# A change to a kernel

A Trainium2 kernel in Tile. Each change is traced through the code before it is run; then its result is given, and at the end why.

## The inputs

The reference program's inputs, by name, type and shape:

~~~text
L0_attn_x: float32 [16, 1024, 256]
L0_attn_ln_gamma: float32 [256]
L0_attn_ln_beta: float32 [256]
L0_attn_Wq: float32 [256, 256]
L0_attn_bq: float32 [256]
L0_attn_Wk: float32 [256, 256]
L0_attn_bk: float32 [256]
L0_attn_Wv: float32 [256, 256]
L0_attn_bv: float32 [256]
L0_attn_Wo: float32 [256, 256]
L0_attn_bo: float32 [256]
L0_ffn_combine_weights: float32 [2048, 8]
L0_ffn_top_idx: int32 [512, 8]
L0_ffn_W1: float32 [8, 256, 1024]
L0_ffn_b1: float32 [8, 1024]
L0_ffn_W2: float32 [8, 1024, 256]
L0_ffn_b2: float32 [8, 256]
L0_c: float32 [16, 256]
L0_wmod: float32 [256, 1536]
~~~

## The kernel

This version passes the check below. Parts that the changes do not touch are left out, as marked.

~~~python
from contextlib import ExitStack
import numpy as np
import concourse.bass as bass
import concourse.tile as tile
from concourse import mybir
from concourse.bass import ts
from concourse.masks import make_identity
from concourse._compat import with_exitstack
F32 = mybir.dt.float32
BF16 = mybir.dt.bfloat16
F32R = mybir.dt.float32r
I32 = mybir.dt.int32
# ... lines 13 to 15 left out
P = 128
# ... lines 17 to 46 left out
):
    nc = tc.nc
    B, L, D = x.shape
    H = 16
    DH = D // H
    KC = D // P
    NT = L // P
    GH = 4
    NG = H // GH
    W = 32
    QC = 512
    QW = 256
    NC = L // QC
    TC = QC // P
    scale = 1.0 / float(np.sqrt(DH))
    const = ctx.enter_context(tc.tile_pool(name="const", bufs=1))
    dram = ctx.enter_context(tc.tile_pool(name="dram", bufs=1, space=bass.MemoryType.DRAM))
    ident = const.tile([P, P], F32, name="ident")
    make_identity(nc, ident)
    eps = const.tile([P, NT], F32, name="eps")
    nc.vector.memset(eps, EPS)
    mhalf = const.tile([P, NT], F32, name="mhalf")
    nc.vector.memset(mhalf, -0.5)
    C, E = top_idx.shape
    NCT = C // P
    N = combine.shape[0]
    shift = L.bit_length() - 1
    assert L == 1 << shift
# ... lines 75 to 83 left out
            out_offset=None,
            in_=table,
            in_offset=bass.IndirectOffsetOnAxis(ap=index, axis=0),
        )
    mod_a = dram.tile([B, 3 * D], F32, name="mod_a")
    mod_b = dram.tile([B, 2 * D], F32, name="mod_b")
    mod_g = dram.tile([B, D], F32, name="mod_g")
    mod_c = dram.tile([B, 3 * D], F32, name="mod_c")
# ... lines 92 to 105 stand in the diff
    NF = FF // P
    def big_tile(shape, name):
        return big.tile(shape, F32, name=name, tag="x")
    def weights_1(e):
        X[e]["w1"] = big_tile([P, KC, FF], f"w1_{e}")
        nc.sync.dma_start(out=X[e]["w1"], in_=W1[e].rearrange("(k p) f -> p k f", p=P))
    def weights_2(e):
        X[e]["w2"] = big_tile([P, NF, D], f"w2_{e}")
        nc.sync.dma_start(out=X[e]["w2"], in_=W2[e].rearrange("(k p) d -> p k d", p=P))
    def first_mod():
        X[0]["mod"] = big_tile([P, NCT, 2 * D], "modg_0")
    def rows_mod(e, t):
        gather(X[e]["mod"][:, t, :], mod_b[:, :], bidx[:, t, e : e + 1])
    with ExitStack() as actx:
        wts = actx.enter_context(tc.tile_pool(name="wts", bufs=1))
        ps_s = actx.enter_context(tc.tile_pool(name="ps_s", bufs=6, space=bass.MemoryType.PSUM))
        ps_1 = actx.enter_context(tc.tile_pool(name="ps_1", bufs=1, space=bass.MemoryType.PSUM))
        two = actx.enter_context(tc.tile_pool(name="two", bufs=2))
        wk = actx.enter_context(tc.tile_pool(name="wk", bufs=2))
        S = [dict() for _ in range(B)]
        def load_x(b):
            S[b]["x"] = big_tile([P, NT, D], f"x_{b}")
            for half in range(NC):
                nc.sync.dma_start(
                    out=S[b]["x"][:, ts(half, TC), :],
                    in_=x[b, ts(half, QC), :].rearrange("(t p) d -> p t d", p=P),
                )
        def load_mod(b):
            S[b]["mod"] = two.tile([P, 3, D], F32, name=f"mod_{b}", tag="mod", bufs=4)
            nc.sync.dma_start(
                out=S[b]["mod"].rearrange("p a d -> p (a d)"),
# ... lines 137 to 141 left out
        def spare(tag, name):
            return wk.tile([P, QC], F32, name=name, tag=tag)
        c_sb = wts.tile([P, KC, B], F32, name="c_sb")
        sg = wts.tile([P, KC, B], F32, name="sg")
        wm = [wk.tile([P, GH, QC], F32, name=f"wm{k}", tag="p", bufs=3) for k in range(KC)]
        wm = [t.rearrange("p g q -> p (g q)") for t in wm]
        mod = wk.tile([P, GH, QC], F32, name="mod", tag="p", bufs=3).rearrange("p g q -> p (g q)")
# ... lines 149 to 151 left out
        wo_sb = wts.tile([P, KC, D], F32, name="wo_sb")
# ... lines 153 to 156 left out
        cosT = wts.tile([P, L], F32, name="cosT")
        sinT = wts.tile([P, L], F32, name="sinT")
# ... lines 159 to 163 left out
        def modulation(half):
# ... lines 165 to 167 left out
            for n in range(2):
                ps = ps_s.tile([P, QC], F32, name=f"pmod{half}_{n}", tag="s")
# ... lines 170 to 178 left out
            sc, g = m3[:, D : 2 * D], m3[:, 2 * D : 3 * D]
# ... lines 180 to 193 left out
        def tables():
            for dst, tab, o in ((cosT, tabs[0], 0), (sinT, tabs[1], 1)):
                for c in range(NC):
                    wide = spare("rot10", f"wide_{o}_{c}").rearrange("p (t q) -> p t q", q=P)
# ... lines 198 to 216 left out
        def indices():
            nc.sync.dma_start(out=idx, in_=top_idx.rearrange("(t p) e -> p t e", p=P))
            nc.vector.tensor_single_scalar(bidx, idx, shift, ALU.arith_shift_right)
            nc.vector.tensor_scalar_min(widx, idx, float(N - 1))
            nc.vector.tensor_copy(idxf, idx)
            ptok = ps_1.tile([NCT * E, P], F32, name="ptok", tag="misc")
            nc.tensor.transpose(ptok, idxf.rearrange("p t e -> p (t e)"), ident)
            tok = wts.tile([NCT * E, P], F32, name="tok")
            nc.scalar.copy(tok, ptok)
            nc.sync.dma_start(out=tok_d[:, :], in_=tok)
        v_tiles = [
            wts.tile([P, NT, H * VW + W - VW], F32, name=f"v_pad{n}", tag=f"v_pad{n}") for n in range(2)
# ... lines 229 to 233 left out
        ops_d = [dram.tile([2, H, DH, L], F32, name=f"ops{n}", tag=f"ops{n}") for n in range(2)]
        def constants():
            nc.gpsimd.memset(dmask, 0.0)
            nc.gpsimd.affine_select(
# ... lines 238 to 242 left out
                pattern=[[-1, P]],
                channel_multiplier=1,
            )
            one = spare("rot11", "one")[:GH, :]
            nc.vector.memset(one, 1.0)
            for n in range(RING):
                nc.vector.memset(q_ring[n], 0.0)
                nc.gpsimd.memset(k_ring[n], 0.0)
                nc.sync.dma_start(
                    out=k_ring[n][DH::W, :].rearrange("h (c t) -> h c t", c=NC),
                    in_=one[:, None, :].to_broadcast([GH, NC, QC]),
                )
            for t in v_tiles:
                nc.gpsimd.memset(t, 0.0)
                nc.vector.memset(
# ... lines 258 to 264 stand in the diff
            def stat(of, i):
                if i == 0:
# ... lines 267 to 280 stand in the diff
                if u == 0:
                    mine["n"] = wk.tile([P, TC], F32, name=f"nmr_{of}_{b}_{half}", tag="nmr")
                    nc.vector.scalar_tensor_tensor(mine["n"], mine["mean"], -1.0, mine["r"], ALU.mult, ALU.mult)
                h = s["h", half]
                for i in (2 * u, 2 * u + 1):
                    nc.scalar.activation(
                        h[:, i, :],
                        s["x"][:, half * TC + i, :] if of == "x" else h[:, i, :],
                        AF.Identity,
                        bias=mine["n"][:, i : i + 1],
                        scale=mine["r"][:, i : i + 1],
                    )
            def row(n):
                return (bo_bc[:, None, :] if n is None else s["mod"][:, n : n + 1, :]).to_broadcast([P, 2, D])
            def turn(u, n, op):
                h = s["h", half][:, ts(u, 2), :]
                passes.tensor_tensor(h, h, row(n), op)
            def rest(u, n, op):
                if n is None and u == 0 and b > 0:
                    mine["rest"] = wk.tile([P, TC, D], F32, name=f"r_{b}_{half}", tag="r", bufs=1)
                elif n is None and u == 0:
                    if half == 0:
                        s["rest"] = big_tile([P, NT, D], "r_0")
                    mine["rest"] = s["rest"][:, ts(half, TC), :]
                r = mine["rest"][:, ts(u, 2), :]
                (passes if n is None else nc.gpsimd).tensor_tensor(r, s["h", half][:, ts(u, 2), :] if n is None else r, row(n), op)
# ... lines 307 to 312 stand in the diff
                + [("v", lambda u=u: norm("x", u)) for u in range(2)]
                + [("g", lambda u=u: turn(u, 1, ALU.mult)) for u in range(2)]
                + [("g", lambda u=u: turn(u, 0, ALU.add)) for u in range(2)]
                + [("v", lambda i=i: stat("h", i)) for i in range(TC)]
                + [("g", lambda: whole("h"))]
                + [("g", lambda u=u: rest(u, None, ALU.add)) for u in range(2)]
                + [("v", lambda u=u: norm("h", u)) for u in range(2)]
                + [("g", lambda u=u: rest(u, 2, ALU.mult)) for u in range(2)]
                + [("g", lambda u=u: onto(u)) for u in range(2)]
            )
        def step_xT(b, half, k):
            s = S[b]
            if k == 0:
                s["xnT", half] = wk.tile([P, KC, QC], F32, name=f"xnT_{b}_{half}", tag="xnT")
# ... lines 327 to 329 left out
            else:
                pt = ps_1.tile([P, TC, P], F32, name=f"ptx_{b}_{half}_{k}", tag="misc")
            for i in range(TC):
                nc.tensor.transpose(pt[:, i, :], s["h", half][:, i, ts(k, P)], ident)
            nc.scalar.activation(
                s["xnT", half][:, k, :],
                pt.rearrange("p t q -> p (t q)"),
                AF.Identity,
# ... lines 338 to 343 stand in the diff
            if b == 0:
                ps = ps_s.tile([P, QC], F32, name=f"pqk_{b}_{half}_{n}_{e}_{u}", tag="s")[:, :QW]
            else:
                ps = ps_1.tile([P, QW], F32, name=f"pqk_{b}_{half}_{n}_{e}_{u}", tag="misc")
            for k in range(KC):
# ... lines 349 to 370 stand in the diff
            pv = ps_1.tile([P, D], F32, name=f"pv_{b}_{t}", tag="misc")
            for k in range(KC):
                nc.tensor.matmul(
                    pv,
                    lhsT=S[b]["xnT", t // TC][:, k, ts(t % TC, P)],
                    rhs=wv_sb[:, k, :],
                    start=(k == 0),
                    stop=(k == KC - 1),
                )
            nc.scalar.copy(
                v_tiles[b % 2][:, t, 0 : H * VW].rearrange("p (h c) -> p h c", c=VW)[:, :, 0:DH],
                pv.rearrange("p (h d) -> p h d", d=DH),
            )
        def prepare(b):
            return (
                [[lambda half=half, k=k: step_xT(b, half, k) for k in range(KC)] for half in range(NC)],
                [
                    [
# ... lines 389 to 391 left out
                        for u in range(QC // QW)
                    ]
                    for half in range(NC)
                ],
                [[lambda half=half, n=n: step_rot(b, half, n) for n in range(2)] for half in range(NC)],
                [lambda t=t: step_v(b, t) for t in range(NT)],
            )
        def slot(b, G):
            return (b * NG + G) % RING
        def operands(b, G, half=None):
            cols = slice(0, L) if half is None else ts(half, QC)
            for n, ring in enumerate((q_ring, k_ring)):
                dst = ring[slot(b, G)]
                for h in range(GH):
                    nc.sync.dma_start(
                        out=dst[W * h : W * h + DH, cols], in_=ops_d[b % 2][n, G * GH + h, :, cols]
                    )
                if n == 0 and (b, G) != (0, 0):
                    zero = dmask[:GH, None, 0:QW].to_broadcast([GH, L // QW, QW])
                    nc.sync.dma_start(out=dst[DH::W, :].rearrange("h (c t) -> h c t", t=QW), in_=zero)
# ... lines 412 to 434 stand in the diff
                        return
                    masked = wk.tile([P, QC], F32, name=f"masked_{b}_{G}_{i}_{h}", tag="masked", bufs=1)
                    nc.vector.tensor_tensor_reduce(
                        out=masked[:, 0:w],
                        in0=sc[:, 0:w],
                        in1=dmask[:, QC - w : QC],
                        scale=-1.0,
                        scalar=mt[half][:, 0, h, i % TC : i % TC + 1] if c else -NEG,
                        op0=ALU.add,
                        op1=ALU.min,
                        accum_out=dst,
                    )
                return product, rest
            def place(half):
                n = GH * TC
                pt = ps_1.tile([n, P], F32, name=f"pm_{b}_{G}_{half}", tag="misc")
                nc.tensor.transpose(pt, mt[half][:, half].rearrange("p h t -> p (h t)"), ident)
                mr = wk.tile([n, P], F32, name=f"mr_{b}_{G}_{half}", tag="mr")
                nc.scalar.copy(mr, pt)
# ... lines 454 to 511 stand in the diff
                oT = wk.tile([P, QC], F32, name=f"oT_{b}_{G}_{c}", tag="oT")
                nc.scalar.copy(oT, acc[c])
                def turn():
                    pt = ps_1.tile([P, TC, P], F32, name=f"po_{b}_{G}_{c}", tag="misc")
                    for k in range(TC):
# ... lines 517 to 534 stand in the diff
                if b + 1 == B:
                    pt = ps_s.tile([P, QC], F32, name=f"pn_{b}_{c}_{k}", tag="s").rearrange("p (t q) -> p t q", q=P)
                else:
                    pt = ps_1.tile([P, TC, P], F32, name=f"pn_{b}_{c}_{k}", tag="misc")
                for i in range(TC):
                    nc.tensor.transpose(pt[:, i, :], s["o", c][:, i, ts(k, P)], ident)
                nc.scalar.copy(oTs[c][:, k, :], pt.rearrange("p t q -> p (t q)"))
            def out_(c, t):
                t0 = c * TC + t
                if b + 1 == B:
                    po = ps_s.tile([P, QC], F32, name=f"pw_{b}_{t0}", tag="s")[:, :D]
                else:
                    po = ps_1.tile([P, D], F32, name=f"pw_{b}_{t0}", tag="misc")
                for k in range(KC):
# ... lines 549 to 564 stand in the diff
                        )
                if t % 2 == 0 or (b, c) == (B - 1, NC - 1):
                    return
                nc.gpsimd.tensor_tensor(y, y, s["x"][:, t0 - 1 : t0 + 1, :], ALU.add)
                for dst in (rows, out):
                    nc.sync.dma_start(
                        out=dst[b * L + (t0 - 1) * P : b * L + (t0 + 1) * P, :].rearrange("(t p) d -> p t d", p=P),
                        in_=y,
                    )
# ... lines 574 to 582 stand in the diff
                want = -(-len(items) * (at - first + 1) // (last - first - 3))
                count = {"v": 0, "g": 0}
                while n < min(want, len(items)):
                    kind, item = items[n]
                    if kind == "v" and (count["g"] or count["v"] == 2) or kind == "g" and room[at] <= 0:
                        break
                    room[at] -= kind == "g"
                    count[kind] += 1
# ... lines 591 to 603 stand in the diff
        with tc.manual_schedule(engines=ORDERED | {ET.SP}):
            nc.sync.dma_start(out=c_sb, in_=cT.rearrange("(k p) b -> p k b", p=P))
            load_wm(0)
            load_x(0)
            raw = [spare("rot00", f"raw{n}").rearrange("p (k n) -> p k n", k=KC) for n in range(2)]
            tabs = [
                spare("rot01", f"tab{n}")[:, : NT * DH].rearrange("p (t d) -> p t d", d=DH) for n in range(2)
            ]
            for n, src in enumerate((Wq, Wk)):
                nc.scalar.dma_start(out=raw[n], in_=src.rearrange("(k p) n -> p k n", p=P))
            for n, src in enumerate((rope_cos, rope_sin)):
                nc.scalar.dma_start(out=tabs[n], in_=src)
            nc.scalar.activation(sg, c_sb, AF.Sigmoid)
            nc.scalar.dma_start(out=wo_sb, in_=Wo.rearrange("(k p) n -> p k n", p=P))
            nc.scalar.dma_start(out=bvc, in_=bv.rearrange("(k p) -> p k", p=P))
            nc.scalar.dma_start(out=bo_bc, in_=bo.partition_broadcast(P))
            for n, src in enumerate((bq, bk)):
# ... lines 621 to 625 left out
            hs = [steps_h(0, half) for half in range(NC)]
            turns, turned, rots, vs = prep[0]
            do(hs[0][:5])
            modulation(0)
            load_mod(0)
            do(hs[1][:5])
# ... lines 632 to 635 left out
            do(hs[0][5:7] + hs[1][5:7])
            tables()
            output_bias()
            do(hs[0][7:11] + hs[0][16:18] + hs[1][7:11] + hs[0][11:16] + hs[0][18:20])
            do(turns[0])
# ... lines 641 to 644 left out
            do(hs[1][16:18] + hs[1][11:16] + hs[1][18:20])
            for half in range(NC):
                if half:
                    do(turns[1])
                for n in range(2):
                    do(turned[half][4 * n : 4 * n + 4] + rots[half][n : n + 1])
                operands(0, 0, half)
            units, place = maxima(0, 0)
            def own(n):
                product, rest = units[n]
# ... lines 655 to 673 stand in the diff
            do(prep[1][0][0][:1])
        actx.enter_context(tc.manual_schedule(engines=ORDERED))
        for b in range(B):
            at0 = b * NG * NS
            at = lambda n, items: extra[at0 + n].extend(items)
            w = [at0 + n for n in wide]
            t = [at0 + n for n in narrow]
            each(prep[b][3][NT - 2 :], w[0:2])
# ... lines 682 to 727 stand in the diff
                    lambda e=e, t=t: gather(cw[:, e, t, :], combine[:, :], widx[:, t, e : e + 1])
                )
        behind = None
        for b in range(B):
            for G in range(NG):
# ... lines 733 to 771 stand in the diff
    fc = ctx.enter_context(tc.tile_pool(name="fc", bufs=1))
    fw = ctx.enter_context(tc.tile_pool(name="fw", bufs=2))
    fk = ctx.enter_context(tc.tile_pool(name="fk", bufs=2))
    fps = ctx.enter_context(tc.tile_pool(name="fps", bufs=2, space=bass.MemoryType.PSUM))
    ctx.enter_context(tc.manual_schedule(engines=ORDERED))
    fx = ctx.enter_context(tc.tile_pool(name="fx", bufs=4))
    b1_sb = fc.tile([P, E, NF], F32, name="b1_sb")
    tokb = fc.tile([P, NCT, E, P], F32, name="tokb")
    times = fc.tile([P, E, NCT], F32, name="times")
    mv = fc.tile([P, E, NCT, 2], F32, name="fmv")
    rstd = fc.tile([P, E, NCT], F32, name="frstd")
# ... lines 783 to 785 left out
    def rows_gate(e):
        X[e]["gate"] = fw.tile([P, NCT, D], F32, name=f"gate_{e}", tag="gate")
        for t in range(NCT):
            gather(X[e]["gate"][:, t, :], mod_g[:, :], bidx[:, t, e : e + 1])
    def rows_x(e):
        X[e]["x"] = fx.tile([P, NCT, D], F32, name=f"xg_{e}", tag="xg")
        for t in range(NCT):
            gather(X[e]["x"][:, t, :], rows[:, :], idx[:, t, e : e + 1])
    ALL = range(NCT)
    def stats(e, at=ALL):
        st = fk.tile([P, NCT, 6], F32, name=f"fst_{e}_{at[0]}", tag="fst")
        for t in at:
            nc.vector.bn_stats(st[:, t, :], X[e]["x"][:, t, :])
        for t in at:
            nc.vector.bn_aggr(mv[:, e, t, :], st[:, t, :])
    def powers(e, at=ALL):
        r = rstd[:, e, at[0] : at[-1] + 1]
        nc.gpsimd.tensor_tensor(r, mv[:, e, at[0] : at[-1] + 1, 1], eps[:, : len(at)], ALU.add)
        nc.gpsimd.tensor_tensor(r, r, mhalf[:, : len(at)], ALU.pow)
    def hidden(e, at=ALL):
        s = X[e]
        if at[0] == 0:
            s["hn"] = fk.tile([P, NCT, D], F32, name=f"hn_{e}", tag="hn")
        for t in at:
            nc.vector.tensor_scalar(
                s["hn"][:, t, :], s["x"][:, t, :], mv[:, e, t, 0:1], rstd[:, e, t : t + 1], ALU.subtract, ALU.mult
# ... lines 812 to 814 left out
        nc.vector.tensor_tensor(hn, hn, s["mod"][:, part, D : 2 * D], ALU.mult)
        nc.vector.tensor_tensor(hn, hn, s["mod"][:, part, 0:D], ALU.add)
    def turned(e, at=ALL):
# ... lines 818 to 821 left out
        for k in range(KC):
# ... lines 823 to 825 left out
            copy = nc.vector.tensor_copy if e else nc.scalar.copy
            copy(s["hT"][:, k, at[0] * P : (at[-1] + 1) * P], s["pt"][k][:, part, :].rearrange("p t q -> p (t q)"))
    def first(e):
# ... lines 829 to 847 left out
    def second(e):
        s = X[e]
        y = fk.tile([P, NCT, D], F32, name=f"fy_{e}", tag="fy")
        for t in range(NCT):
            po = fps.tile([P, D], F32, name=f"fo_{e}_{t}", tag="fo")
            for f in range(NF):
                nc.tensor.matmul(
                    po, lhsT=s["gT"][:, f, ts(t, P)], rhs=s["w2"][:, f, :], start=(f == 0), stop=(f == NF - 1)
# ... lines 856 to 881 left out
    for at in halves:
        stats(0, at)
        powers(0, at)
    for at in halves:
# ... lines 886 to 928 left out
def laid_out(inputs):
    a = {k: np.asarray(v) for k, v in inputs.items()}
    _, L, D = a["L0_attn_x"].shape
    E, FF = a["L0_ffn_b1"].shape
# ... lines 933 to 955 left out
def build(arrays):
    import concourse.bacc as bacc
    nc = bacc.Bacc("TRN2", target_bir_lowering=False, num_devices=1)
    args = [
        nc.dram_tensor(n, v.shape, mybir.dt.from_np(v.dtype), kind="ExternalInput").ap()
        for n, v in arrays.items()
    ]
    B, L, D = arrays["in_x_dram"].shape
    args.append(nc.dram_tensor("out_0_dram", (B * L, D), F32, kind="ExternalOutput").ap())
# ... lines 965 to 972 left out
~~~

## The check

Each version is built for the chip and then run in the instruction-level simulator with its race detector on. The run must end, and the outputs must be finite and agree with the reference within bounds. A version can fail by a data race, a semaphore race, a deadlock, NaN or inf, wrong values, a read of memory that it has not written, or a refusal by the build. The simulator fills memory that was never written with NaN and refuses most reads of bytes that still belong to an earlier tile. Tile gives a tile its slot at its first write; tiles of one tag take their slots in the order in which the code first writes them, while other ready work may be reordered; a deadlock over slots is found when the kernel is built.

## Change 1, to the kernel above

~~~diff
--- before.py
+++ after.py
@@ -92,14 +92,18 @@
     rows = dram.tile([B * L, D], F32, name="rows")
     VW = DH + 1
     HD = DH // 2
-    blocks = [(c, j) for c in range(NC) for j in range((c + 1) * TC)]
+    blocks = [[(c, j)] for c in range(NC) for j in range((c + 1) * TC)]
+    MAX_BLOCKS = (
+        [[(i, 0)] for i in range(TC - 1, -1, -1)]
+        + [[(i, 0)] for i in range(TC, NT)]
+        + [[(i, 1)] for i in range(NT - 1, TC - 1, -1)]
+    )
+    for units in (blocks, MAX_BLOCKS):
+        for last in (NC * TC + TC - 1, TC - 1):
+            units[last - 1] += units.pop(last)
     NS = len(blocks)
-    mid = TC
-    MAX_BLOCKS = (
-        [(i, 0) for i in range(TC - 1, -1, -1)]
-        + [(i, 0) for i in range(TC, NT)]
-        + [(i, 1) for i in range(NT - 1, TC - 1, -1)]
-    )
+    mid = TC - 1
+    PAIRS = mid - 1, NS - 1
     big = ctx.enter_context(tc.tile_pool(name="big", bufs=4))
     X = [dict() for _ in range(E)]
     FF = W1.shape[2]
@@ -258,7 +262,7 @@
                     t[:, :, 0 : H * VW].rearrange("p t (h c) -> p t h c", c=VW)[:, :, :, DH : DH + 1], 1.0
                 )
         max_d = [dram.tile([NC, GH, QC], F32, name=f"max{n}", tag=f"max{n}") for n in range(2)]
-        def steps_h(b, half):
+        def steps_h(b, half, named=False):
             s = S[b]
             mine = {}
             passes = nc.vector if (b, half) == (0, 0) else nc.gpsimd
@@ -267,14 +271,18 @@
                     mine["st"] = wk.tile([P, TC, 6], F32, name=f"st_{of}_{b}_{half}", tag="st")
                 src = s["x"][:, half * TC + i, :] if of == "x" else s["h", half][:, i, :]
                 nc.vector.bn_stats(mine["st"][:, i, :], src)
+            def moments(of):
+                mine["mv"] = wk.tile([P, TC, 2], F32, name=f"mv_{of}_{b}_{half}", tag="mv")
+                for i in range(TC):
+                    nc.vector.bn_aggr(mine["mv"][:, i, :], mine["st"][:, i, :])
+                mine["mean"] = mine["mv"][:, :, 0]
+            def power(of):
+                mine["r"] = wk.tile([P, TC], F32, name=f"rstd_{of}_{b}_{half}", tag="rstd")
+                nc.gpsimd.tensor_tensor(mine["r"], mine["mv"][:, :, 1], eps[:, :TC], ALU.add)
+                nc.gpsimd.tensor_tensor(mine["r"], mine["r"], mhalf[:, :TC], ALU.pow)
             def whole(of):
-                mv = wk.tile([P, TC, 2], F32, name=f"mv_{of}_{b}_{half}", tag="mv")
-                for i in range(TC):
-                    nc.vector.bn_aggr(mv[:, i, :], mine["st"][:, i, :])
-                mine["r"] = wk.tile([P, TC], F32, name=f"rstd_{of}_{b}_{half}", tag="rstd")
-                mine["mean"] = mv[:, :, 0]
-                nc.gpsimd.tensor_tensor(mine["r"], mv[:, :, 1], eps[:, :TC], ALU.add)
-                nc.gpsimd.tensor_tensor(mine["r"], mine["r"], mhalf[:, :TC], ALU.pow)
+                moments(of)
+                power(of)
             def norm(of, u):
                 if of == "x" and u == 0:
                     s["h", half] = wk.tile([P, TC, D], F32, name=f"h_{b}_{half}", tag="h")
@@ -307,6 +315,20 @@
             def onto(u):
                 xh = s["x"][:, half * TC + 2 * u : half * TC + 2 * u + 2, :]
                 nc.gpsimd.tensor_tensor(xh, xh, mine["rest"][:, ts(u, 2), :], ALU.add)
+            if named:
+                pieces = {f"{of}{i}": lambda of=of, i=i: stat(of, i) for of in "xh" for i in range(TC)}
+                for of in "xh":
+                    pieces[of + " moments"] = lambda of=of: moments(of)
+                    pieces[of + " power"] = lambda of=of: power(of)
+                for u in range(2):
+                    pieces[f"x norm{u}"] = lambda u=u: norm("x", u)
+                    pieces[f"scale{u}"] = lambda u=u: turn(u, 1, ALU.mult)
+                    pieces[f"shift{u}"] = lambda u=u: turn(u, 0, ALU.add)
+                    pieces[f"bias{u}"] = lambda u=u: rest(u, None, ALU.add)
+                    pieces[f"h norm{u}"] = lambda u=u: norm("h", u)
+                    pieces[f"gate{u}"] = lambda u=u: rest(u, 2, ALU.mult)
+                    pieces[f"onto{u}"] = lambda u=u: onto(u)
+                return pieces
             return (
                 [("v", lambda i=i: stat("x", i)) for i in range(TC)]
                 + [("g", lambda: whole("x"))]
@@ -338,6 +360,11 @@
                 bias=bet[:, k : k + 1],
                 scale=gam[:, k : k + 1],
             )
+        between = []
+        defer = [False]
+        def drain():
+            while between:
+                between.pop(0)()
         def step_qk(b, half, n, e, u):
             s = S[b]
             xt = s["xnT", half]
@@ -349,22 +376,25 @@
                 nc.tensor.matmul(
                     ps, lhsT=wqk[:, k, n, e, :], rhs=xt[:, k, ts(u, QW)], start=(k == 0), stop=(k == KC - 1)
                 )
-            for f, tab in enumerate((cosT, sinT)):
+            def times(f, tab):
                 if u == 0:
-                    s["rot", e, f] = wk.tile([P, QC], F32, name=f"rot_{b}_{half}_{n}_{e}_{f}", tag=f"rot{e}{f}")
+                    s["rot", half, n, e, f] = wk.tile([P, QC], F32, name=f"rot_{b}_{half}_{n}_{e}_{f}", tag=f"rot{e}{f}")
                 nc.vector.scalar_tensor_tensor(
-                    s["rot", e, f][:, ts(u, QW)],
+                    s["rot", half, n, e, f][:, ts(u, QW)],
                     ps,
                     bcol[:, n, e : e + 1],
                     tab[:, half * QC + u * QW : half * QC + (u + 1) * QW],
                     ALU.add,
                     ALU.mult,
                 )
+            between.extend([lambda: times(0, cosT), lambda: times(1, sinT)])
+            if not defer[0]:
+                drain()
         def step_rot(b, half, n):
             s = S[b]
-            first, second = s["rot", 0, 0], s["rot", 0, 1]
-            nc.gpsimd.tensor_tensor(first, first, s["rot", 1, 1], ALU.subtract)
-            nc.gpsimd.tensor_tensor(second, second, s["rot", 1, 0], ALU.add)
+            first, second = s["rot", half, n, 0, 0], s["rot", half, n, 0, 1]
+            nc.gpsimd.tensor_tensor(first, first, s["rot", half, n, 1, 1], ALU.subtract)
+            nc.gpsimd.tensor_tensor(second, second, s["rot", half, n, 1, 0], ALU.add)
             for o, t in ((0, first), (HD, second)):
                 nc.sync.dma_start(out=ops_d[b % 2][n, :, o : o + HD, ts(half, QC)], in_=t)
         def step_v(b, t):
@@ -412,23 +442,30 @@
         def maxima(b, G):
             mt = {}
             q, k = q_ring[slot(b, G)], k_ring[slot(b, G)]
-            def block(i, c):
-                half = i // TC
+            def unit(parts):
+                half = parts[0][0] // TC
                 if half not in mt:
                     mt[half] = wk.tile([P, half + 1, GH, TC], F32, name=f"mt_{b}_{G}_{half}", tag=f"mt{half}")
-                w = min(QC, (i + 1) * P - c * QC)
+                w = [min(QC, (i + 1) * P - c * QC) for i, c in parts]
                 def product(h):
+                    i, c = parts[0]
                     sc = ps_s.tile([P, QC], F32, name=f"m_{b}_{G}_{i}_{c}_{h}", tag="s")
                     rows = slice(W * h, W * (h + 1))
-                    nc.tensor.matmul(
-                        sc[:, 0:w],
-                        lhsT=q[rows, ts(i, P)],
-                        rhs=k[rows, c * QC : c * QC + w],
-                        start=True,
-                        stop=True,
-                    )
+                    for n, (i, c) in enumerate(parts):
+                        nc.tensor.matmul(
+                            sc[:, sum(w[:n]) : sum(w[: n + 1])],
+                            lhsT=q[rows, ts(i, P)],
+                            rhs=k[rows, c * QC : c * QC + w[n]],
+                            start=True,
+                            stop=True,
+                        )
                     return sc
                 def rest(h, sc):
+                    for n, (i, c) in enumerate(parts):
+                        least(h, i, c, w[n], sc[:, sum(w[:n]) : sum(w[: n + 1])])
+                        if between and (n or len(parts) == 1):
+                            between.pop(0)()
+                def least(h, i, c, w, sc):
                     dst = mt[half][:, c, h, i % TC : i % TC + 1]
                     if c < half:
                         nc.vector.tensor_reduce(dst, sc[:, 0:w], AX.X, ALU.max, negate=True)
@@ -454,58 +491,67 @@
                 d = max_d[G % 2]
                 nc.sync.dma_start(out=d[half].rearrange("h (t p) -> (h t) p", p=P), in_=mr)
                 nc.sync.dma_start(out=q[DH::W, ts(half, QC)], in_=d[half])
-            units = [block(*u) for u in MAX_BLOCKS]
+            units = [unit(u) for u in MAX_BLOCKS]
             return units, place
         def attend(b, G):
             s = S[b]
             acc, ps = {}, {}
             q, k = q_ring[slot(b, G)], k_ring[slot(b, G)]
-            def scores(c, j):
-                q0 = max(c * QC, j * P)
-                w = (c + 1) * QC - q0
+            def spans(parts):
+                o = 0
+                for c, j in parts:
+                    q0 = max(c * QC, j * P)
+                    w = (c + 1) * QC - q0
+                    yield c, j, q0 - c * QC, o, o + w
+                    o += w
+            def scores(parts):
+                places = list(spans(parts))
+                c, j = parts[0]
+                end = places[-1][-1]
                 def product(h):
                     sc = ps_s.tile([P, QC], F32, name=f"s_{b}_{G}_{c}_{j}_{h}", tag="s")
                     rows = slice(W * h, W * (h + 1))
-                    nc.tensor.matmul(
-                        sc[:, 0:w],
-                        lhsT=k[rows, ts(j, P)],
-                        rhs=q[rows, q0 : q0 + w],
-                        start=True,
-                        stop=True,
-                    )
+                    for c_, j_, q0, o, e in places:
+                        nc.tensor.matmul(
+                            sc[:, o:e],
+                            lhsT=k[rows, ts(j_, P)],
+                            rhs=q[rows, c_ * QC + q0 : (c_ + 1) * QC],
+                            start=True,
+                            stop=True,
+                        )
                     return sc
                 def rest(h, sc):
                     if h == 0:
                         ps[c, j] = wk.tile([P, GH, QC], F32, name=f"p_{b}_{G}_{c}_{j}", tag="p", bufs=3)
                     p = ps[c, j]
-                    nc.scalar.activation(p[:, h, 0:w], sc[:, 0:w], AF.Exp, scale=scale)
-                    if h == GH - 1 and j * P >= c * QC:
+                    nc.scalar.activation(p[:, h, 0:end], sc[:, 0:end], AF.Exp, scale=scale)
+                    if h % 2 == 1 and j * P >= c * QC:
+                        mine = p[:, h - 1 : h + 1, :].rearrange("p h (n w) -> p h n w", n=2)[:, :, : len(parts), 0:P]
                         nc.gpsimd.affine_select(
-                            out=p[:, :, 0:P],
-                            in_=p[:, :, 0:P],
+                            out=mine,
+                            in_=mine,
                             compare_op=ALU.is_ge,
                             fill=0.0,
                             base=0,
-                            pattern=[[0, GH], [1, P]],
+                            pattern=[[0, 2], [0, len(parts)], [1, P]],
                             channel_multiplier=-1,
                         )
                 return product, rest
-            def values(c, j):
+            def values(parts):
                 v = v_tiles[b % 2]
-                q0 = max(c * QC, j * P)
-                w = (c + 1) * QC - q0
-                last = (c + 1) * TC - 1
-                if j == 0:
-                    acc[c] = ps_1.tile([P, QC], F32, name=f"o_{b}_{G}_{c}", tag="acc")
-                for g in range(GH):
-                    h = G * GH + g
-                    nc.tensor.matmul(
-                        acc[c][W * g : W * (g + 1), QC - w : QC],
-                        lhsT=v[:, j, h * VW : h * VW + W],
-                        rhs=ps[c, j][:, g, 0:w],
-                        start=(j == 0),
-                        stop=(j == last),
-                    )
+                p = ps[parts[0]]
+                for c, j, q0, o, e in spans(parts):
+                    if j == 0:
+                        acc[c] = ps_1.tile([P, QC], F32, name=f"o_{b}_{G}_{c}", tag="acc")
+                    for g in range(GH):
+                        h = G * GH + g
+                        nc.tensor.matmul(
+                            acc[c][W * g : W * (g + 1), q0:QC],
+                            lhsT=v[:, j, h * VW : h * VW + W],
+                            rhs=p[:, g, o:e],
+                            start=(j == 0),
+                            stop=(j == (c + 1) * TC - 1),
+                        )
             def finish(c):
                 if G == 0:
                     s["o", c] = wk.tile([P, TC, D], F32, name=f"o_{b}_{c}", tag=f"o{c}")
@@ -517,18 +563,22 @@
                         nc.tensor.transpose(pt[:, k, :], oT[:, ts(k, P)], ident)
                     p4 = pt.rearrange("p t (g c) -> p t g c", c=W)
                     rden = wk.tile([P, TC, GH], F32, name=f"rden_{b}_{G}_{c}", tag="rden")
-                    nc.vector.reciprocal(rden, p4[:, :, :, DH])
-                    nc.vector.tensor_tensor(
-                        s["o", c][:, :, G * GH * DH : (G + 1) * GH * DH].rearrange("p t (g d) -> p t g d", d=DH),
-                        p4[:, :, :, 0:DH],
-                        rden[:, :, :, None].to_broadcast([P, TC, GH, DH]),
-                        ALU.mult,
-                    )
+                    def divided():
+                        nc.vector.tensor_tensor(
+                            s["o", c][:, :, G * GH * DH : (G + 1) * GH * DH].rearrange("p t (g d) -> p t g d", d=DH),
+                            p4[:, :, :, 0:DH],
+                            rden[:, :, :, None].to_broadcast([P, TC, GH, DH]),
+                            ALU.mult,
+                        )
+                    between.extend([lambda: nc.vector.reciprocal(rden, p4[:, :, :, DH]), divided])
                 return turn
             return scores, values, finish
         def project(b):
             s = S[b]
             oTs = {}
+            def gated():
+                s["wo"] = wk.tile([P, KC, D], F32, name=f"wo_{b}", tag="wo", bufs=1)
+                nc.gpsimd.tensor_tensor(s["wo"], wo_sb, s["mod"][:, 2:3, :].to_broadcast([P, KC, D]), ALU.mult)
             def turn(c, k):
                 if k == 0:
                     oTs[c] = wk.tile([P, KC, QC], F32, name=f"onT_{b}_{c}", tag="onT")
@@ -549,16 +599,18 @@
                     nc.tensor.matmul(
                         po,
                         lhsT=oTs[c][:, k, ts(t, P)],
-                        rhs=wo_sb[:, k, :],
+                        rhs=s["wo"][:, k, :],
                         start=(k == 0),
                         stop=(k == KC - 1),
                     )
                 if t % 2 == 0:
                     s["y"] = wk.tile([P, 2, D], F32, name=f"y_{b}_{t0}", tag="y")
                 y = s["y"]
-                nc.vector.tensor_tensor(y[:, t % 2, :], po, s["mod"][:, 2, :], ALU.mult)
                 if (b, c) == (B - 1, NC - 1):
-                    nc.vector.tensor_tensor(y[:, t % 2, :], y[:, t % 2, :], s["x"][:, t0, :], ALU.add)
+                    nc.vector.tensor_tensor(y[:, t % 2, :], po, s["x"][:, t0, :], ALU.add)
+                else:
+                    nc.scalar.copy(y[:, t % 2, :], po)
+                if (b, c) == (B - 1, NC - 1):
                     for dst in (rows, out):
                         nc.sync.dma_start(
                             out=dst[b * L + t0 * P : b * L + (t0 + 1) * P, :], in_=y[:, t % 2, :]
@@ -574,9 +626,9 @@
             return [
                 ([lambda c=c, k=k: turn(c, k) for k in range(KC)], [lambda c=c, t=t: out_(c, t) for t in range(TC)])
                 for c in range(NC)
-            ]
+            ], gated
         extra = [[] for _ in range((B + 1) * NG * NS)]
-        room = [1, 1, 0, 3, 3, 3, 3, 2, 2, 1, 0, 1] * (B * NG)
+        inside = [[] for _ in range((B + 1) * NG * NS)]
         def spread(items, first, last):
             n = 0
             for at in range(first, last):
@@ -591,13 +643,35 @@
                     extra[at].append(item)
                     n += 1
             assert n == len(items), (n, len(items), first, last)
-        wide = [G * NS + n for G in range(NG) for n in range(NS) if n % TC < 2 or TC <= n < NS - 2]
+        room = [1, 1, 1, 3, 3, 3, 2, 2, 1, 1] * (B * NG)
+        wide = [G * NS + n for G in range(NG) for n in range(NS) if n not in PAIRS]
+        def steps(places):
+            return [G * NS + n for G, group in enumerate(places) for n in group]
+        QK = steps([(3, 4, 5, 6, 7), (0, 3, 4, 5, 6, 7), (0, 1, 3, 4, 5), ()])
+        ROT = steps([(7,), (5,), (2, 6), ()])
+        VALUES = steps([(8,), (1, 8), (), (1, 7, 8)])
+        OUT = steps([(), (), (6, 7, 8), (0,)]), steps([(), (), (), (3, 4, 5, 6)])
+        H_AT = (
+            "x0 0 7, x1 0 8, x2 0 9, x3 0 9, x moments 1 0, x power 1 0, x norm0 1 1, scale0 1 3, x norm1 1 4, "
+            "shift0 1 4, scale1 1 5, shift1 1 6, h0 1 7, h1 1 8, h2 1 9, h3 1 9, h moments 2 0, h power 2 0, "
+            "bias0 2 3, bias1 2 4, h norm0 2 4, gate0 2 4, h norm1 2 5, gate1 2 5, onto0 2 5, onto1 2 5",
+            "x0 1 0, x1 1 1, x2 1 2, x3 1 2, x moments 1 7, x power 1 7, x norm0 1 8, scale0 1 9, x norm1 2 1, "
+            "shift0 2 1, scale1 2 3, shift1 2 3, h0 2 7, h1 2 8, h2 2 9, h3 2 9, h moments 3 0, h power 3 0, "
+            "bias0 3 2, bias1 3 2, gate0 3 3, gate1 3 3, h norm0 3 4, h norm1 3 5, onto0 3 5, onto1 3 5",
+        )
+        def place_h(b, half, at0):
+            pieces = steps_h(b, half, named=True)
+            for entry in H_AT[half].split(", "):
+                name, G, n = entry.rsplit(" ", 2)
+                dve = name[:2] in ("x0", "x1", "x2", "x3", "h0", "h1", "h2", "h3") or name.endswith("moments")
+                (inside if dve else extra)[at0 + int(G) * NS + int(n)].append(pieces.pop(name))
+            assert not pieces, pieces.keys()
         narrow = [G * NS + n for G in range(NG) for n in (TC - 1, NS - 1)]
         def each(items, places):
             for item, n in zip(items, places, strict=True):
                 extra[n].append(item)
         prep = [prepare(b) for b in range(B)]
-        proj = [project(b) for b in range(B)]
+        proj, gated = zip(*(project(b) for b in range(B)))
         def do(items):
             for item in items:
                 (item[1] if isinstance(item, tuple) else item)()
@@ -655,19 +729,19 @@
                 tiles = [product(h) for h in range(GH)]
                 for h in range(GH):
                     rest(h, tiles[h])
-            for n in range(TC):
+            for n in range(mid):
                 own(n)
             do(hs[0][20:] + hs[1][20:])
             operands(0, 1)
             modulation(1)
             next_h = [steps_h(1, half) for half in range(NC)]
-            for n in range(TC, NS):
+            for n in range(mid, NS):
                 own(n)
-                if n == TC:
+                if n == mid:
                     place(0)
-                m = n - TC
+                m = n - mid
                 do(vs[: NT - 2][m : m + 1])
-                do(next_h[0][3 * m : 3 * m + 3])
+                do(next_h[0][4 * m : 4 * m + 4])
             place(1)
             indices()
             load(2)
@@ -682,46 +756,47 @@
             if b + 1 < B:
                 turns, turned, rots, vs = prep[b + 1]
                 each(turns[0][1:], t[0:1])
-                each(turns[1], t[1:3] if b else [at0 + NS + 2, at0 + NS + 3])
-                each(turned[0], w[2:10])
-                each(turned[1], w[10:18])
-                for rot, n in zip(rots[0] + rots[1], (w[5], at0 + NS + 3, w[13], at0 + 2 * NS + 3), strict=True):
-                    extra[n].append(rot)
-                    room[n] -= 2
-                each(vs[0:2], w[22:24])
-                each(vs[2 : NT - 2], w[24:26] + w[30:32])
+                each(turns[1], t[1:3] if b else [at0 + NS + mid - 1, at0 + NS + mid])
+                each(turned[0] + turned[1], [at0 + n for n in QK])
+                for rot, n in zip(rots[0] + rots[1], ROT, strict=True):
+                    extra[at0 + n].append(rot)
+                    room[at0 + n] -= 2
+                each(vs[: NT - 2], [at0 + n for n in VALUES])
             if b + 2 < B:
                 each(prep[b + 2][0][0][:1], t[7:8])
             if b + 1 == B:
+                at(0, [gated[b - 1]])
                 for c, (pn, pw) in enumerate(proj[b - 1]):
                     each(pn, t[2 * c : 2 * c + 2])
                     each(pw, w[8 * c + 8 : 8 * c + 12])
                 at(2, [lambda: weights_1(0), first_mod])
-                at(2 * NS + 8, [lambda: weights_2(0)])
+                at(2 * NS + mid + 4, [lambda: weights_2(0)])
                 for n in range(NCT):
                     at(NS + TC + n, [lambda n=n: rows_mod(0, n)])
                 end = at0 + 3 * NS + mid + 3
+                at(3 * NS, [gated[b]])
                 pn, pw = proj[b][0]
                 each(pn, [end, end + 1])
-                each(pw, range(end + 1, end + 5))
+                each(pw, [end + 1, end + 2, end + 3, end + 3])
             elif b > 0:
+                at(2 * NS + 4, [gated[b - 1]])
                 for c, (pn, pw) in enumerate(proj[b - 1]):
                     each(pn, t[3 + 2 * c : 5 + 2 * c])
-                    each(pw, (w[18:22], w[26:30])[c])
-                    for n in ((w[19], w[21]), (w[27], w[29]))[c]:
-                        room[n] -= 1
+                    each(pw, [at0 + n for n in OUT[c]])
             if b == 0:
                 spread(next_h[1], 0, NS + 2)
-            if b + 2 < B:
-                ends = (TC + 2, 2 * NS + 3) if b else (NS + 2, 2 * NS + 7)
-                spread(steps_h(b + 2, 0), at0 + ends[0], at0 + ends[1])
-                spread(steps_h(b + 2, 1), at0 + ends[1], at0 + NG * NS)
+            if b + 2 < B and b == 0:
+                spread(steps_h(b + 2, 0), NS + 2, 2 * NS + 6)
+                spread(steps_h(b + 2, 1), 2 * NS + 6, NG * NS)
+            elif b + 2 < B:
+                for half in range(NC):
+                    place_h(b + 2, half, at0)
             if b + 3 < B:
                 at(NG * NS - 1, [lambda b=b: load(b + 3)])
             for G in range(NG):
                 nb, nG = (b, G + 2) if G + 2 < NG else (b + 1, G + 2 - NG)
                 if nb < B:
-                    at(G * NS + 6, [lambda nb=nb, nG=nG: operands(nb, nG)])
+                    at(G * NS + (8 if nb > b and nG == 0 else 5), [lambda nb=nb, nG=nG: operands(nb, nG)])
         for e in range(E):
             for t in range(NCT):
                 extra[(B - 2) * NG * NS + e * NCT + t].append(
@@ -733,39 +808,53 @@
                 nb, nG = (b, G + 1) if G + 1 < NG else (b + 1, 0)
                 units, place = maxima(nb, nG) if nb < B else ([], None)
                 scores, values, finish = attend(b, G)
-                for n, (c, j) in enumerate(blocks):
-                    kinds = [(scores(c, j), 0)] + ([(units[n], 1)] if units else [])
+                for n, parts in enumerate(blocks):
+                    kinds = [(scores(parts), 0)] + ([(units[n], 1)] if units else [])
+                    step = (b * NG + G) * NS + n
+                    between.extend(inside[step])
                     def burst(pair):
                         made = []
                         for hh in range(2):
                             for (product, rest), other in kinds:
                                 h = 2 * (1 - pair if other else pair) + hh
                                 made.append((rest, h, product(h)))
+                        return made
+                    def finished(made):
                         for rest, h, sc in made:
                             rest(h, sc)
-                    burst(0)
+                    made = burst(0)
+                    if n == mid - 1 and behind or n == NS - 1 and units:
+                        ahead, between[:] = between[:], []
+                        turn()
+                        between.extend(ahead)
+                    finished(made)
                     if not units:
-                        burst(1)
+                        finished(burst(1))
                     if n == 0 and behind:
-                        behind[0](*blocks[-1])
+                        behind[0](blocks[-1])
                         turn = behind[1](1)
                         if behind[2]:
                             behind[2](1)
                     elif n > 0:
-                        values(*blocks[n - 1])
+                        values(blocks[n - 1])
                         if n == mid:
                             turn = finish(0)
                         if n == mid + 2 and place:
                             place(0)
                     if units:
-                        burst(1)
-                    if n == (NS - 2 if units else mid + 2) or n == 2 and behind:
+                        finished(burst(1))
+                    drain()
+                    if not units and n == mid + 2:
                         turn()
-                    for item in extra[(b * NG + G) * NS + n]:
+                        drain()
+                    defer[0] = bool(units) and n in (0, NS - 4, NS - 3)
+                    for item in extra[step]:
                         item()
+                    defer[0] = False
                 behind = values, finish, place
-        behind[0](*blocks[-1])
+        behind[0](blocks[-1])
         behind[1](1)()
+        drain()
         for items in proj[B - 1][1]:
             for item in items:
                 item()
~~~

### Trace

1. Hunks in order.
- Blocks: entries become lists, two pops per list; `NS`, `mid` and `PAIRS` change.
- `steps_h`: `whole` splits into `moments` and `power`; a `named` dictionary is added.
- `step_qk`: queue `between`, flag `defer`; rot tiles keyed by (half, n, e, f); PSUM tag `misc` is held longer.
- `maxima`, `attend`: two matmuls may share one `ps_s` bank; `affine_select` covers two heads.
- `finish`: the reciprocal and the multiply go to `between`.
- `project`: new tile `wo` (tag "wo", bufs=1); evacuation moves to ScalarE.
- Schedule: `room`, `QK`, `ROT`, `VALUES`, `OUT`, `H_AT`, `operands` times.
- Main loop: `turn()` sits between products and rests; drains are added.

2. Sizes. `W = 32` must hold `VW = DH + 1`, and `room` had 12 entries for 12 blocks, which gives NC=2, TC=4, NT=8; with D=256, DH=16 and KC=2. `units[last - 1] += units.pop(last)` runs for 11, then 3. `blocks` becomes (0,0), (0,1), [(0,2),(0,3)], (1,0)...(1,5), [(1,6),(1,7)]: NS=10, mid=3, PAIRS=2,9. `MAX_BLOCKS` becomes (3,0), (2,0), [(1,0),(0,0)], (4..7,0), (7,1), (6,1), [(5,1),(4,1)]. The new `room` has 10 entries, so the lengths agree.

3. Does a pair overrun a bank, or does the second `start=True` spoil the first? Widths are 256+128=384 of 512 columns. The Trainium skill says in its PSUM page that `first_mm` clears bits over the bank, not data. Each group is one matmul, so nothing accumulates afterwards. Both use row tile `W * h` and each head has its own `sc`, so different row tiles never write one `sc`. Closed.

4. Column arithmetic. For (1,6) `spans` yields q0=256, o=0, e=256; for (1,7) q0=384, o=256, e=384. The matmul reads `q[rows, c_ * QC + q0 : (c_ + 1) * QC]`, 256 and 128 columns. `values` writes `acc[c][..., q0:QC]` from `p[:, g, o:e]`, equal widths. Stop falls on j=3 and j=7.

5. The mask. The view splits 512 into two runs of 256 and takes 0:P of `len(parts)` of them, so columns 0:128 and 256:384: exactly the diagonal heads of both parts. It runs at h=1 and h=3, after heads (0,1) and (2,3) are written. The pattern has 2, len, 128, matching the operand. Everything read has been written by the Exp, since end=384 for a pair. Closed.

6. Maxima. `least` takes an integer `w`; (i,1) units read `mt[half][:, 0, ...]`, written by units 3 to 6 before units 7 to 9. `place(0)` comes at n=5, after unit 2 at n=2; `place(1)` comes at the next n=0. Later units read only q columns of i≥4, so the row that `place(0)` writes does not disturb them.

7. Can `misc` (bufs=1) deadlock? A PE write to a new misc tile must not precede products on which the deferred DVE reads wait. Deferral holds at n=0, 6, 7. QK steps are 3,4,5,6,7,10,13,14,15,16,17,20,21,23,24,25, sixteen for sixteen items. Deferred ones are 6,7,10,16,17,20. In the batches with QK items, the other misc users among the extras are: xT at 3, 9, 13 (12, 13 for b=0) and 39; step_v at 0, 1, 8, 11, 18, 31, 37, 38; pn at 19, 23, 29, 33; out at 26,27,28,30,33..36. None falls in a deferred step. Those at 8, 11 and 18 come after that step's `drain()`.

8. Does the moved `turn()` meet an open misc tile? It runs at n=2 and n=9. Steps 1 and 8 do not defer, and their extras have emitted their readers. Its own `pt` is read by two queued items placed ahead of `ahead`; a maxima rest pops one each, four per step, and `drain()` ends the step. Place uses misc at n=0 and n=5 only. The first G has no `behind`, so an undefined `turn` is not called at n=2; at n=9 `finish(0)` from n=3 has set it. Without `units`, n=5 calls it and drains. No cycle.

9. Rotation order. Item 3 (step 6) is deferred into step 7; the rot at 7 follows that step's drain. Item 4, also at 7, is deferred and makes its tiles in step 8 under key n=1, so the rot at 7 still finds n=0. Rots at 15, 22, 26 follow items 7 (14), 11 (20, popped in 21) and 15 (25). With two buffers per rot tag, the third set at 15 needs the rot at 7, and the fourth at 21 needs the rot at 15. `operands(b+1, 0)` runs at 28, after 26. Closed.

10. `H_AT`. Each string has 26 entries, the number of pieces, so the assert holds. Half 0: stats 7 to 9, moments and power at 10, norms 11 and 14, shift1 16, h stats 17 to 19, moments 20, bias0 23, then h norm0 and gate0 24, onto 25. Bias reads h before the in-place norm. `mv`, `rstd` and `st` of half 1 start at 17, 17 and 10; the third tiles come at 20, 20 and 17, after norm0 at 11, norm1 at 14 and moments at 10. Tag "r" (bufs=1) runs 23–25, then 32–35. `h` of half 0 starts at 11, after the xT at 3; half 1 at 18, after 13.

11. Does `spread` meet `assert n == len(items)`? There are 24 items. For steps 0–11 n runs 2, 5, 8, 11, 13, 16, 18, 20, 21, 22, 23, 24 with room[7]=0: exactly full. For 12–25, with room[15]=1 and room[22]=-1: 2,5,7,8,10,11,13,16,17,18,20,23,24. For 26–39, room[26]=0: 2,5,7,8,9,10,11,13,18,22,24. All complete.
In the prologue `4 * m` with m=0..6 covers the 24.

12. `wo`. `gated[b-1]` runs at 24 before outputs at 26 to 36; in the last batch at 0 before 10 to 24, and `gated[b]` at 30 before 37. One buffer suffices, as each writer follows the last reader. It reads SBUF only, legal for GpSimd. Multiplying Wo's columns by mod row 2 equals gating `po`, and x already received the gated bias through `rest`. ScalarE copies PSUM to SBUF. `weights_2` at 27 follows the last residual use at 24. `wo` adds 2 KiB per partition; the pool total cannot be formed.

13. Ends. `end` = at0+36, so pn 36, 37 and pw 37, 38, 39, 39 stay within 40. `zip(strict=True)` counts match: VALUES 6, OUT 4 and 4, ROT 4. The v tile of b+1 is first written at 8, after its last reader at step 0. After the last block `behind[1](1)()` is followed by `drain()`, before the last projections.

14. Weighing. No fault follows from the printed lines. The riskiest new access is the deferred read of the single misc bank; it closes on `defer[0] = bool(units) and n in (0, NS - 4, NS - 3)` together with the placement lists of step 7. The residue is the SBUF sum and the left-out lines. The forecast is a pass.

Verdict before the run: it passes the check (chance of passing: 85 in 100).

### Result

The version passed the check. It also gave the right result on a Trainium2 chip.

## Why change 1 passed

A near version read memory that it had not written, or went out of bounds:

~~~text
RuntimeError: Attempt to read data for sbuf tensor rot_1_1_0_0_0_1591 (id: 244) accessed memory that's potentially conflicting with
  - rot_1_0_0_0_0_992 (line 381, id: 171)
~~~

From that version to this one:

~~~diff
--- before.py
+++ after.py
@@ -379,7 +379,7 @@
             def times(f, tab):
                 if u == 0:
-                    s["rot", e, f] = wk.tile([P, QC], F32, name=f"rot_{b}_{half}_{n}_{e}_{f}", tag=f"rot{e}{f}")
+                    s["rot", half, n, e, f] = wk.tile([P, QC], F32, name=f"rot_{b}_{half}_{n}_{e}_{f}", tag=f"rot{e}{f}")
                 nc.vector.scalar_tensor_tensor(
-                    s["rot", e, f][:, ts(u, QW)],
+                    s["rot", half, n, e, f][:, ts(u, QW)],
                     ps,
                     bcol[:, n, e : e + 1],
@@ -393,7 +393,7 @@
         def step_rot(b, half, n):
             s = S[b]
-            first, second = s["rot", 0, 0], s["rot", 0, 1]
-            nc.gpsimd.tensor_tensor(first, first, s["rot", 1, 1], ALU.subtract)
-            nc.gpsimd.tensor_tensor(second, second, s["rot", 1, 0], ALU.add)
+            first, second = s["rot", half, n, 0, 0], s["rot", half, n, 0, 1]
+            nc.gpsimd.tensor_tensor(first, first, s["rot", half, n, 1, 1], ALU.subtract)
+            nc.gpsimd.tensor_tensor(second, second, s["rot", half, n, 1, 0], ALU.add)
             for o, t in ((0, first), (HD, second)):
                 nc.sync.dma_start(out=ops_d[b % 2][n, :, o : o + HD, ts(half, QC)], in_=t)
~~~

The weakest place is the rotation in the new schedule. `QK` puts sixteen `step_qk` items at steps 3 to 7, 10, 13 to 17, 20, 21 and 23 to 25; `ROT` puts the four `step_rot` calls at 7, 15, 22 and 26.

At step 15, `each(turned[0] + turned[1], ...)` appends the first item of half 1 ahead of the call for half 0, n=1. Step 15 does not defer, so that item's `times` makes `rot_1_1_0_0_0` at once and writes only columns 0 to 255.

In the near version this replaced `s["rot", 0, 0]`. The rotation meant for half 0, n=1 then read all 512 columns of the new tile. The unwritten columns still belonged to `rot_1_0_0_0_0`, two tiles earlier in that two-buffer tag. The message names this pair.

With `s["rot", half, n, e, f]` the call at 15 finds its own finished tiles. The same holds at 22, after the item at 21 has started half 1, n=1. At 7 deferral alone would have sufficed. The rule is in the code: a late reader that looks up its tile by a key must use one that later writers have not reused by then. The earlier kernel was safe with the short key, since its rotations at 7, 15, 19 and 27 preceded the next sets at 8, 16 and 20.

The trace in hindsight. The forecast was right. Step 9 decided it, by its slot order and its remark on "key n=1". It tested the key only at step 7, where deferral protects even the short key; it did not test 15 and 22, where the key is needed.

Step 7 is false in "None falls in a deferred step": with `n in (0, NS - 4, NS - 3)`, value steps 0 and 37 and output steps 26, 27, 30 and 36 are such steps. The conclusion survives, because none shares a step with a deferred item (6, 7, 10, 16, 17, 20).

The pass settles the SBUF sum left open in step 12. The item order within a half rested on left-out lines.

To carry over. When a reschedule starts the next group's producers before the previous group's consumer is issued, check that the consumer's tile lookup is keyed by group, at every step where the two meet.
